# A change to a kernel

A Trainium2 kernel in raw Bass. Each change is traced through the code before it is run; then its result is given, and at the end why.

## The inputs

From the reference program:

~~~python
kernel_name = 'mk_adaln_d1_jaxref_r8_5e3a0b'
~~~

The reference program's inputs, by name, type and shape:

~~~text
L0_attn_x: float32 [4, 1024, 128]
L0_attn_W_q: float32 [128, 128]
L0_attn_W_k: float32 [128, 128]
L0_attn_W_v: float32 [128, 128]
L0_attn_W_o: float32 [128, 128]
L0_ffn_sg: float32 [352, 128]
L0_ffn_su: float32 [352, 128]
L0_ffn_sd: float32 [128, 352]
L0_ffn_rg: float32 [7, 352, 128]
L0_ffn_ru: float32 [7, 352, 128]
L0_ffn_rd: float32 [7, 128, 352]
L0_ffn_wr: float32 [7, 128]
L0_ffn_rb: float32 [7]
L0_c: float32 [4, 128]
L0_wmod: float32 [128, 768]
~~~

## The kernel

This version passes the check below. Parts that the changes do not touch are left out, as marked.

~~~python
from contextlib import ExitStack
import numpy as np
import concourse.bass as bass
from concourse import mybir
F32 = mybir.dt.float32
BF16 = mybir.dt.bfloat16
F32R = mybir.dt.float32r
ALU = mybir.AluOpType
ACT = mybir.ActivationFunctionType
AX = mybir.AxisListType
B, S, D = 4, 1024, 128
NH, DK = 16, 8
HQ = 4
NG = NH // HQ
NQ = B * NG
T = 128
TB = S // T
NT = B * TB
CH = 512
NP = 3
KR = NP * NP * DK
KM = KR + NP
VW = 32
NE, NI = 7, 352
EX = NE + 1
IC = [(0, 128), (128, 128), (256, 96)]
EPS = 1e-5
SCALE = float(DK) ** -0.5
LOW = -3.0e38
CG = CH // T
STEPS = [(c, k, max(0, k - CG * c) * T) for c in range(S // CH) for k in range(CG * (c + 1))]
NS = len(STEPS)
PIECES = []
for _h in range(HQ):
# ... lines 35 to 41 left out
NM = len(PIECES)
EARLY = NM // HQ
SLOTS = 3
STEP_COST, PIECE_COST = 60, 120
SHIFT_SLOT = (NS - 3) * SLOTS
RING = 3
# ... lines 48 to 52 left out
    slots, total = [], 0
    for s, (_, _, q0) in enumerate(STEPS):
# ... lines 55 to 57 left out
    scale = total / sum(PIECE_COST + x[3] for x in PIECES)
    plan, at = [], 0
    for kind, off, p in pieces + late:
        slot = next((s for end, s in slots if at < end), NS * SLOTS - 1)
# ... lines 62 to 71 left out
        out += [x for x in plan if x[0] == s]
    return out
def adaln_block(nc, x_d, wq_d, wk_d, wv_d, wo_d, sw_g_d, sw_u_d, sw_d_d, wr_d, rb_d, c_d, wmod_d,
                cos_d, sin_d, eye_d, tri_d, out_d):
    KPART = [0, 1, 2, 0, 1]
    qs_d = nc.dram_tensor("q_parts_scratch", [NQ, NP, DK * HQ, S], BF16, kind="Internal").ap()
    ks_d = nc.dram_tensor("k_parts_scratch", [NQ, len(KPART), DK * HQ, S], BF16, kind="Internal").ap()
    ctx = ExitStack()
    with ctx:
        def sb(name, shape, dt=F32, at=None):
            return (at or ctx).enter_context(nc.sbuf_tensor(name, shape, dt))
        def sem(name):
            return ctx.enter_context(nc.semaphore(name))
        xs = sb("xs", [T, NT, D])
        eye = sb("eye", [128, 128])
        wo = sb("wo", [D, D])
        gate_a = sb("gate_a", [128, B, D])
        gate_b = sb("gate_b", [128, B, D])
        mod1 = sb("mod1", [D, 2, B])
        mod2 = sb("mod2", [D, 2, B])
        xn = sb("xn", [T, NT, D])
        o_all = xn[:].rearrange("p t d -> p (t d)").rearrange("p (n k e) -> p n k e", n=NQ, k=TB)
# ... lines 94 to 98 left out
        rb = sb("rb", [128, NE])
        wr = sb("wr", [D, NE])
# ... lines 101 to 106 left out
        tri = sb("tri", [T, CH], at=att)
# ... lines 108 to 115 left out
        wq = sb("wq", [D, 2, D], at=pre)
        wk = sb("wk", [D, 2, D], at=pre)
        wv = sb("wv", [D, D], at=pre)
# ... lines 119 to 121 left out
        wmod = sb("wmod", [D, 6, D], at=pre)
        mag = sb("mag", [128, 2, B * D], at=pre)
        cos = sb("cos", [128, S], at=pre)
        sin = sb("sin", [128, S], at=pre)
# ... lines 126 to 130 left out
        moe = ctx
        h2_hi = sb("h2_hi", [D, NT * T], F32R, at=moe)
        h2_lo = sb("h2_lo", [D, NT * T], F32R, at=moe)
        w_raw = sb("w_raw", [D, 2, 2, NI], at=moe)
        w_hi = sb("w_hi", [D, EX, 2, NI], F32R, at=moe)
        w_lo = sb("w_lo", [D, EX, 2, NI], F32R, at=moe)
        wd = sb("wd", [128, EX, len(IC), D], at=moe)
        o_tile = sb("o_tile", [T, NT, D], at=moe)
        oT = sb("oT", [D, 2, CH], at=moe)
        att_o = sb("att_o", [T, 2, CH], at=moe)
        logit = sb("logit", [T, NT, NE], at=moe)
        prob = sb("prob", [T, NT, NE], at=moe)
        rank = sb("rank", [T, NT, NE], at=moe)
        beats = sb("beats", [T, NT, NE], at=moe)
        rsum = sb("rsum", [T, NT], at=moe)
        route = sb("route", [T, NT, NE], at=moe)
        sg = sb("sg", [128, 3, CH], at=moe)
        hid = sb("hid", [128, 2, len(IC), CH], at=moe)
        acc = sb("acc", [T, 2, CG, D], at=moe)
        ps = ctx.enter_context(nc.psum_tensor("ps", [128, 8, CH], F32))
        s_in0 = sem("s_in0")
        s_in = sem("s_in")
        s_x = [sem(f"s_x_row{b}") for b in range(B)]
        s_link = sem("s_link")
# ... lines 155 to 161 left out
        s_seen_act, s_seen_pool, s_seen_dve = sem("s_seen_act"), sem("s_seen_pool"), sem("s_seen_dve")
# ... lines 163 to 200 left out
        s_lg_free = sem("s_lg_free")
# ... lines 202 to 206 left out
        s_wlo = sem("s_wlo")
        s_wd = sem("s_wd")
        s_gu = sem("s_gu")
        s_silu = sem("s_silu")
        s_hid = sem("s_hid")
        s_dn = sem("s_dn")
        s_dn_free = sem("s_dn_free")
        s_res = sem("s_res")
        s_out = sem("s_out")
        block = ctx.enter_context(nc.Block())
        def quad(i, r):
            return 3 * i + r
        def third(i, r):
            return i + r // 3
        FULL = ring_plan(True, True, True)
        FIRST = ring_plan(False, True, True)
        PRE = [("max", 0, p) for p in range(NM)] + [("shift", 0, None)] + [("max", 1, p) for p in range(EARLY)]
# ... lines 224 to 226 left out
        RL = len(FULL)
# ... lines 228 to 249 left out
                    body(i, r)
            for r in (1, 2, 3):
                body(4, r)
        @block.sync
        def _(sp):
            for dst, src in ((c_t[:], c_d), (wmod[:], wmod_d.rearrange("k (j f) -> k j f", j=6)),
                             (eye[:], eye_d)):
                sp.dma_start(dst, src).then_inc(s_in0, 16)
            xv = x_d.rearrange("(t p) d -> p t d", p=T)
            for b in range(B):
                sp.dma_start(xs[:, b * TB:(b + 1) * TB, :], xv[:, b * TB:(b + 1) * TB, :]).then_inc(s_x[b], 16)
            for dst, src in ((wq[:], wq_d.rearrange("j k m -> k j m")), (wk[:], wk_d.rearrange("j k m -> k j m")),
                             (wv[:], wv_d), (cos[:], cos_d), (sin[:], sin_d), (wo[:], wo_d), (tri[:], tri_d),
                             (wr[:], wr_d), (rb[:], rb_d[0:1, :].to_broadcast((128, NE)))):
                sp.dma_start(dst, src).then_inc(s_in, 16)
            with sp.Fori(0, B) as b:
                for u in range(2):
                    for w, (scr, kept) in enumerate(((qs_d, range(NP)), (ks_d, KPART))):
                        sp.wait_ge(s_parts, (b * 2 + u) * 2 + w + 1)
                        for slot, p in enumerate(kept):
                            dst = scr[bass.ds(b * NG, NG), slot, :, u * CH:(u + 1) * CH]
# ... lines 271 to 279 left out
            def load_shift(i, r):
                m = r % 3
                sp.wait_ge(s_mparts, quad(i, r) + 1)
                for p in range(NP):
                    sp.dma_start(qa[m][KR + p:KR + p + 1, :].rearrange("o (a t) -> o a t", t=T),
                                 mparts[m][:, p, :]).then_inc(s_m_in[m], 16)
            for u in range(2):
                sp.wait_ge(s_spill[u], B * 16 * (NP + len(KPART)) + 16)
            sp.wait_ge(s_fill, 1)
            for r in range(2):
                load_quad(0, r)
            load_shift(0, 0)
            def body(i, r):
                n = quad(i, r)
                if not (isinstance(i, int) and n + 2 >= NQ):
                    if not (isinstance(i, int) and n == 0):
                        sp.wait_ge(s_scores, n * (2 * NS))
                    load_quad(i, r + 2)
                if not (isinstance(i, int) and n + 1 >= NQ):
                    load_shift(i, r + 1)
# ... lines 300 to 303 left out
            for e in range(EX):
                if e >= 2:
                    sp.wait_ge(s_wlo, e - 1)
                sp.dma_start(w_raw[:, e % 2, 0, :], sw_g_d[e, :, :]).then_inc(s_wraw[e % 2], 16)
                sp.dma_start(w_raw[:, e % 2, 1, :], sw_u_d[e, :, :]).then_inc(s_wraw[e % 2], 16)
            ov = out_d.rearrange("(t p) d -> p t d", p=T)
            with sp.Fori(0, B) as b:
                for u in range(2):
                    sp.wait_ge(s_res, b * 2 + u + 1)
                    sp.dma_start(ov[:, bass.ds(b * TB + u * CG, CG), :],
                                 xs[:, bass.ds(b * TB + u * CG, CG), :]).then_inc(s_out, 16)
            sp.wait_ge(s_out, 16 * 2 * B)
        @block.gpsimd
        def _(pool):
            for m in range(3):
                nc.gpsimd.memset(ka[m][64:KM, :], 1.0)
# ... lines 320 to 335 left out
            def body(i, r):
                n = quad(i, r)
                if not (isinstance(i, int) and n + 1 >= NQ):
                    if not (isinstance(i, int) and n == 0):
                        pool.wait_ge(s_pv, n * NS - (NS - 1))
                    values(i, r + 1)
                for s, (c, k, q0) in enumerate(STEPS):
                    if k < CG * c:
                        continue
                    pool.wait_ge(s_exp, n * (2 * NS) + 2 * (s + 1))
                    pool.sem_inc(s_seen_pool, 1)
                    p = probs[s % 4][:, :, 0:T]
                    nc.gpsimd.affine_select(out=p, in_=p, compare_op=ALU.is_ge, fill=0.0, base=0,
                                            pattern=[[0, HQ], [1, T]], channel_multiplier=-1).then_inc(s_mask, 1)
            quads(pool, body)
            for e in range(EX):
                pool.wait_ge(s_whi, e + 1)
                nc.gpsimd.tensor_tensor(w_lo[:, e, :, :], w_raw[:, e % 2, :, :], w_hi[:, e, :, :].bitcast(F32),
                                        ALU.subtract).then_inc(s_wlo, 1)
        @block.scalar
        def _(act):
            act.wait_ge(s_in0, 48)
            nc.scalar.activation(c_s[:], c_t[:], ACT.Silu).then_inc(s_csilu, 1)
            act.wait_ge(s_var, 1)
            nc.scalar.activation(rstd[:], rstd[:], ACT.Sqrt).then_inc(s_std, 1)
            act.wait_ge(s_mod, 1)
# ... lines 362 to 391 left out
            def body(i, r):
                n = quad(i, r)
                first = isinstance(i, int) and n == 0
                for s, (c, k, q0) in enumerate(STEPS):
                    if not (first and s < 4):
                        act.wait_ge(s_pv, n * NS + s - 3)
                    for h in range(2):
                        act.wait_ge(s_scores, n * (2 * NS) + 2 * s + h + 1)
                        nc.scalar.activation(probs[s % 4][:, 2 * h:2 * h + 2, 0:CH - q0], ps[:, 2 * h:2 * h + 2, q0:CH],
                                             ACT.Exp, scale=SCALE).then_inc(s_exp, 1)
                    if s == 1 and not first:
                        copy_out(i, r - 1, 1, None)
                    if s == 5:
                        copy_out(i, r, 0, None)
# ... lines 406 to 428 left out
            for e in range(EX // 2, EX):
                first_part(e)
            act.wait_ge(s_max7, 1)
            nc.scalar.activation(prob[:], logit[:], ACT.Exp).then_inc(s_exp7, 1)
            with act.Fori(0, B) as b:
                for u in range(2):
                    for e in range(EX):
                        for c, (i0, w) in enumerate(IC):
                            g = (b * 2 + u) * (EX * len(IC)) + e * len(IC) + c
                            act.wait_ge(s_gu, g + 1)
                            act.wait_ge(s_hid, g + 1)
                            nc.scalar.activation(sg[0:w, c, :], ps[0:w, 2 * c, :], ACT.Silu).then_inc(s_silu, 1)
        @block.vector
        def _(dve):
            chain = [0]
            def link(ins):
                chain[0] += 1
                ins.then_inc(s_link, 1)
                dve.wait_ge(s_link, chain[0])
            V = nc.vector
# ... lines 449 to 451 left out
            dve.sem_inc(s_gated, 2)
            dve.sem_inc(s_lg_free, 2)
            dve.sem_inc(s_hid, len(IC))
            dve.sem_inc(s_dn_free, 2)
            for u in range(2):
                dve.sem_inc(s_spill[u], 16)
            def tile_stats(t0, count):
                for j in range(count):
                    V.bn_stats(stats[:, bass.ds(t0 + j, 1), :].rearrange("p o s -> p (o s)"),
                               xs[:, bass.ds(t0 + j, 1), :].rearrange("p o s -> p (o s)"))
# ... lines 462 to 498 left out
                link(V.tensor_tensor(mag[:, 1, :], ps[:, bank, :], mag[:, 1, :], ALU.max))
                link(V.scalar_tensor_tensor(g[:].rearrange("p b d -> p (b d)"), mag[:, 0, :], -1.0, mag[:, 1, :],
                                            ALU.add, ALU.mult))
            dve.sem_inc(s_mod, 1)
            dve.wait_ge(s_in, 16 * 9)
            with dve.Fori(0, B) as b:
                for u in range(2):
                    n = b * 2 + u
                    dve.wait_ge(s_spill[u], b * (16 * (NP + len(KPART))) + 16)
                    part = [[qk_parts[:, u, w, p, :] for p in range(NP)] for w in range(2)]
                    ra = [rot[:, u, w, 0, :] for w in range(2)]
# ... lines 510 to 540 left out
            AUX = 7
# ... lines 542 to 612 left out
            def body(i, r):
                n = quad(i, r)
                plan = plan_of(i, r)
                lk = [0]
                first = isinstance(i, int) and n == 0
                lbase = l0 if first else n * AUX + (l0 - 2)
                rbase = ring_base(i, r)
                for k, (s, kind, off, what) in enumerate(plan):
                    if k and kind == "norm" and plan[k - 1][1] == "norm":
                        dve.wait_ge(s_ring_free, rbase + k)
                    dve.wait_ge(s_ring, rbase + (k + 1))
                    ring_item(i, r, k, kind, off, what, (lbase, lk))
                    if kind == "max" and what == NM - 1:
                        dve.wait_ge(s_ring_free, rbase + (k + 1))
                        full_max((r + off) % 3)
# ... lines 628 to 635 left out
            def tile_pair(b, u):
                return b * TB + u * CG
# ... lines 638 to 685 left out
                    V.tensor_tensor(beats[:, :, j + 1:NE], pj.to_broadcast((T, NT, NE - 1 - j)), prob[:, :, j + 1:NE], ALU.is_ge)
                link(V.memset(beats[:, :, j:j + 1], 0.0))
                link(V.tensor_tensor(rank[:], rank[:], beats[:], ALU.add))
            link(V.tensor_scalar(rank[:], rank[:], 1.5, None, ALU.is_lt))
            link(V.tensor_tensor(prob[:], prob[:], rank[:], ALU.mult))
            link(V.reduce_sum(rsum[:], prob[:], AX.X))
            link(V.reciprocal(rsum[:], rsum[:]))
            link(V.tensor_tensor(route[:], prob[:], rsum[:].unsqueeze(2).to_broadcast((T, NT, NE)), ALU.mult))
            base4 = chain[0]
            def gather(b, u, e):
                d = (b * 2 + u) * EX + e
                dve.wait_ge(s_dn, d + 1)
                src = ps[:, 6 + e % 2, :].rearrange("p (j d) -> p j d", j=CG)
                if e == 0:
                    V.tensor_copy(acc[:, u, :, :], src).then_inc(s_dn_free, 1)
                else:
                    dve.wait_ge(s_dn_free, d + 2)
                    for j in range(CG):
                        w = route[:, bass.ds(b * TB + (u * CG + j), 1), e - 1]
                        last = V.scalar_tensor_tensor(acc[:, u, j, :], src[:, j, :], w, acc[:, u, j, :],
                                                      ALU.mult, ALU.add)
                    last.then_inc(s_dn_free, 1)
            def finish(b, u):
                n = b * 2 + u
                dve.wait_ge(s_dn_free, (n + 1) * EX + 2)
                V.tensor_tensor(acc[:, u, :, :], acc[:, u, :, :], gate_b[:, bass.ds(b, 1), :].to_broadcast((T, CG, D)),
                                ALU.mult).then_inc(s_link, 1)
                dve.wait_ge(s_link, n + (base4 + 1))
                xt = xs[:, bass.ds(tile_pair(b, u), CG), :]
                V.tensor_tensor(xt, xt, acc[:, u, :, :], ALU.add).then_inc(s_res, 1)
            with dve.Fori(0, B) as b:
                for u in range(2):
                    for e in range(EX):
                        for c, (i0, w) in enumerate(IC):
                            g = (b * 2 + u) * (EX * len(IC)) + e * len(IC) + c
                            dve.wait_ge(s_silu, g + 1)
                            V.tensor_tensor(hid[0:w, e % 2, c, :], sg[0:w, c, :], ps[0:w, 2 * c + 1, :],
                                            ALU.mult).then_inc(s_hid, 1)
                        if e:
                            gather(b, u, e - 1)
                    gather(b, u, EX - 1)
                    finish(b, u)
        @block.tensor
        def _(pe):
            MM = nc.tensor.matmul
            pe.wait_ge(s_in0, 48)
            pe.wait_ge(s_csilu, 1)
            for k, j in enumerate((0, 1, 3, 4)):
                MM(ps[:, 0, k * B:(k + 1) * B], wmod[:, j, :], c_s[:], start=True, stop=True)
            pe.wait_ge(s_cb, 1)
            for bank, j in ((1, 2), (2, 5)):
                for b in range(B):
                    last = MM(ps[:, bank, b * D:(b + 1) * D], c_b[:, b, :], wmod[:, j, :], start=True, stop=True)
            last.then_inc(s_modps, 1)
            pe.wait_ge(s_mod, 1)
            pe.wait_ge(s_in, 16 * 9)
            for b in range(B):
                for u in range(2):
                    n = b * 2 + u
# ... lines 745 to 863 left out
                    for j in range(CG):
                        last = MM(ps[:, 6 + u, j * NE:(j + 1) * NE], hT[:, u, j * T:(j + 1) * T], wr[:], start=True, stop=True)
                    last.then_inc(s_lg, 1)
            pe.wait_ge(s_lg_free, 2 + 2 * B)
            pe.wait_ge(s_split2, 2 * B)
            pe.wait_ge(s_wlo, EX)
            pe.wait_ge(s_wd, 16 * len(IC))
            def down(b, u, e):
                d = (b * 2 + u) * EX + e
                pe.wait_ge(s_hid, (d + 2) * len(IC))
                pe.wait_ge(s_dn_free, d + 1)
                for j in range(CG):
                    for c, (i0, w) in enumerate(IC):
                        last = MM(ps[:, 6 + e % 2, j * D:(j + 1) * D], hid[0:w, e % 2, c, j * T:(j + 1) * T],
                                  wd[0:w, e, c, :], start=(c == 0), stop=(c == len(IC) - 1))
                last.then_inc(s_dn, 1)
            with pe.Fori(0, B) as b:
                for u in range(2):
                    cols = bass.ds((b * 2 + u) * CH, CH)
                    for e in range(EX):
                        d = (b * 2 + u) * EX + e
                        for c, (i0, w) in enumerate(IC):
                            pe.wait_ge(s_hid, d * len(IC) + c + 1)
                            for g in range(2):
                                trio = ((w_hi, h2_hi), (w_lo, h2_hi), (w_hi, h2_lo))
                                for k, (wt, ht) in enumerate(trio):
                                    last = MM(ps[0:w, 2 * c + g, :], wt[:, e, g, i0:i0 + w], ht[:, cols],
                                              start=(k == 0), stop=(k == 2))
                            last.then_inc(s_gu, 1)
                        if e:
                            down(b, u, e - 1)
                    down(b, u, EX - 1)
_INS = ["x", "wq", "wk", "wv", "wo", "gate", "up", "down", "wr", "rb", "c", "wmod", "cos", "sin", "eye", "tri"]
def kernel(L0_attn_x, L0_attn_W_q, L0_attn_W_k, L0_attn_W_v, L0_attn_W_o, L0_ffn_sg, L0_ffn_su, L0_ffn_sd,
           L0_ffn_rg, L0_ffn_ru, L0_ffn_rd, L0_ffn_wr, L0_ffn_rb, L0_c, L0_wmod):
    import concourse.bacc as bacc
# ... lines 900 to 905 left out
    def both(w):
        return np.stack([rows(w, False), rows(w, True)])
# ... lines 908 to 910 left out
    cos = np.cos(ang)[:, dim // 2].T
    sin = np.sin(ang)[:, dim // 2].T * np.where(dim % 2 == 0, -1.0, 1.0)[:, None]
    tri = np.zeros((T, CH), np.float32)
    tri[:, CH - T:] = np.where(np.arange(T)[None, :] > np.arange(T)[:, None], LOW, 0.0)
    def experts(shared, routed):
        return np.concatenate([np.asarray(shared)[None], np.asarray(routed)])
    vals = [
        np.asarray(L0_attn_x).reshape(B * S, D), both(L0_attn_W_q), both(L0_attn_W_k),
        np.asarray(L0_attn_W_v).T, np.asarray(L0_attn_W_o).T,
        experts(L0_ffn_sg, L0_ffn_rg).transpose(0, 2, 1), experts(L0_ffn_su, L0_ffn_ru).transpose(0, 2, 1),
        experts(L0_ffn_sd, L0_ffn_rd).transpose(0, 2, 1), np.asarray(L0_ffn_wr).T,
        np.asarray(L0_ffn_rb).reshape(1, NE), np.asarray(L0_c).T, np.asarray(L0_wmod),
        cos.astype(np.float32), sin.astype(np.float32), np.eye(128, dtype=np.float32), tri,
    ]
    nc = bacc.Bacc("TRN2", target_bir_lowering=False, num_devices=1)
    arrays, args = {}, []
    for name, a in zip(_INS, vals):
        a = np.ascontiguousarray(a)
        arrays[f"in_{name}"] = a
        args.append(nc.dram_tensor(f"in_{name}", a.shape, mybir.dt.from_np(a.dtype), kind="ExternalInput").ap())
    out = nc.dram_tensor("out", (B * S, D), F32, kind="ExternalOutput").ap()
# ... lines 932 to 935 left out
~~~

## The check

Each version is built for the chip and then run in the instruction-level simulator with its race detector on. The run must end, and the outputs must be finite and agree with the reference within bounds. A version can fail by a data race, a semaphore race, a deadlock, NaN or inf, wrong values, a read of memory that it has not written, or a refusal by the build. The simulator fills memory that was never written with NaN and refuses most reads of bytes that still belong to an earlier tile.

## Change 1, to the kernel above

~~~diff
--- before.py
+++ after.py
@@ -4,6 +4,7 @@
 from concourse import mybir
 F32 = mybir.dt.float32
 BF16 = mybir.dt.bfloat16
+I32 = mybir.dt.int32
 F32R = mybir.dt.float32r
 ALU = mybir.AluOpType
 ACT = mybir.ActivationFunctionType
@@ -28,6 +29,15 @@
 SCALE = float(DK) ** -0.5
 LOW = -3.0e38
 CG = CH // T
+TOP = 2
+ST = (TOP * B * S + NE * (T - 1)) // T
+RW = D + 2 * NE
+assert ST % 2 == 0
+CST, _at = {}, 0
+for _name, _w in (("before", T), ("ones", T), ("steps", NT), ("tiles", ST), ("token", NT), ("pad", RW)):
+    CST[_name] = (_at, _w)
+    _at += _w
+CSTW = _at
 STEPS = [(c, k, max(0, k - CG * c) * T) for c in range(S // CH) for k in range(CG * (c + 1))]
 NS = len(STEPS)
 PIECES = []
@@ -72,10 +82,12 @@
         out += [x for x in plan if x[0] == s]
     return out
 def adaln_block(nc, x_d, wq_d, wk_d, wv_d, wo_d, sw_g_d, sw_u_d, sw_d_d, wr_d, rb_d, c_d, wmod_d,
-                cos_d, sin_d, eye_d, tri_d, out_d):
+                cos_d, sin_d, eye_d, tri_d, cst_d, out_d):
     KPART = [0, 1, 2, 0, 1]
     qs_d = nc.dram_tensor("q_parts_scratch", [NQ, NP, DK * HQ, S], BF16, kind="Internal").ap()
     ks_d = nc.dram_tensor("k_parts_scratch", [NQ, len(KPART), DK * HQ, S], BF16, kind="Internal").ap()
+    slot_d = nc.dram_tensor("slot_rows_scratch", [ST * T, RW], F32, kind="Internal").ap()
+    y_d = nc.dram_tensor("routed_results_scratch", [TOP * B * S + T, D], F32, kind="Internal").ap()
     ctx = ExitStack()
     with ctx:
         def sb(name, shape, dt=F32, at=None):
@@ -87,6 +99,8 @@
         wo = sb("wo", [D, D])
         gate_a = sb("gate_a", [128, B, D])
         gate_b = sb("gate_b", [128, B, D])
+        mod2_rows = sb("mod2_rows", [128, 2, B, D])
+        cst = sb("cst", [128, CSTW])
         mod1 = sb("mod1", [D, 2, B])
         mod2 = sb("mod2", [D, 2, B])
         xn = sb("xn", [T, NT, D])
@@ -135,7 +149,8 @@
         w_hi = sb("w_hi", [D, EX, 2, NI], F32R, at=moe)
         w_lo = sb("w_lo", [D, EX, 2, NI], F32R, at=moe)
         wd = sb("wd", [128, EX, len(IC), D], at=moe)
-        o_tile = sb("o_tile", [T, NT, D], at=moe)
+        rows = sb("rows", [T, NT, RW], at=moe)
+        o_tile = rows[:, :, 0:D]
         oT = sb("oT", [D, 2, CH], at=moe)
         att_o = sb("att_o", [T, 2, CH], at=moe)
         logit = sb("logit", [T, NT, NE], at=moe)
@@ -143,10 +158,35 @@
         rank = sb("rank", [T, NT, NE], at=moe)
         beats = sb("beats", [T, NT, NE], at=moe)
         rsum = sb("rsum", [T, NT], at=moe)
-        route = sb("route", [T, NT, NE], at=moe)
-        sg = sb("sg", [128, 3, CH], at=moe)
-        hid = sb("hid", [128, 2, len(IC), CH], at=moe)
+        sel = sb("sel", [T, NT, NE], at=moe)
+        tot = sb("tot", [T, NT, NE], at=moe)
+        scan = sb("scan", [T, 2, NT, NE], at=moe)
+        reached = sb("reached", [T, NE, NT], at=moe)
+        tcount = sb("tcount", [T, NE], at=moe)
+        tend = sb("tend", [T, 2, NE], at=moe)
+        tbase = sb("tbase", [T, NE], at=moe)
+        passed = sb("passed", [1, ST, NE], at=moe)
+        expert_f = sb("expert_f", [1, ST], at=moe)
+        expert = sb("expert", [1, ST], I32, at=moe)
+        slot_f = sb("slot_f", [T, TOP, NT], at=moe)
+        slot = sb("slot", [T, TOP, NT], I32, at=moe)
         acc = sb("acc", [T, 2, CG, D], at=moe)
+        sg = sb("sg", [128, 2, NI], at=moe)
+        srow = sb("srow", [T, 2, RW], at=moe)
+        shared_only = ExitStack()
+        sgs = sb("sgs", [128, 3, CH], at=shared_only)
+        hid = sb("hid", [128, 2, len(IC), CH], at=shared_only)
+        shared_only.close()
+        h_hi = sb("h_hi", [D, 2, T], F32R, at=moe)
+        h_lo = sb("h_lo", [D, 2, T], F32R, at=moe)
+        hid_s = sb("hid_s", [T, 2, NI], at=moe)
+        hidT = sb("hidT", [128, 2, len(IC), T], at=moe)
+        y_s = sb("y_s", [T, 2, D], at=moe)
+        s_weight = sb("s_weight", [T, ST], at=moe)
+        s_dest_f = sb("s_dest_f", [T, ST], at=moe)
+        s_dest = sb("s_dest", [T, 2], I32, at=moe)
+        y_in = [h2_hi[:].bitcast(F32).rearrange("p (t d) -> p t d", t=NT),
+                h2_lo[:].bitcast(F32).rearrange("p (t d) -> p t d", t=NT)]
         ps = ctx.enter_context(nc.psum_tensor("ps", [128, 8, CH], F32))
         s_in0 = sem("s_in0")
         s_in = sem("s_in")
@@ -211,6 +251,27 @@
         s_hid = sem("s_hid")
         s_dn = sem("s_dn")
         s_dn_free = sem("s_dn_free")
+        s_shared = sem("s_shared")
+        s_sel = sem("s_sel")
+        s_prefix = sem("s_prefix")
+        s_slot = sem("s_slot")
+        s_pad_out = sem("s_pad_out")
+        s_scatter = sem("s_scatter")
+        s_srow = [sem(f"s_srow{j}") for j in range(2)]
+        s_rowT = sem("s_rowT")
+        s_meta = sem("s_meta")
+        s_h_hi = sem("s_h_hi")
+        s_h_lo = sem("s_h_lo")
+        s_sgu = sem("s_sgu")
+        s_ssilu = sem("s_ssilu")
+        s_shid = sem("s_shid")
+        s_shidT = sem("s_shidT")
+        s_hidT = sem("s_hidT")
+        s_sdn = sem("s_sdn")
+        s_y = sem("s_y")
+        s_dest_i = sem("s_dest_i")
+        s_y_out = [sem(f"s_y_out{j}") for j in range(2)]
+        s_y_in = [sem(f"s_y_in{b}") for b in range(B)]
         s_res = sem("s_res")
         s_out = sem("s_out")
         block = ctx.enter_context(nc.Block())
@@ -250,6 +311,22 @@
                     body(i, r)
             for r in (1, 2, 3):
                 body(4, r)
+        def slot_steps(eng, first, last, body):
+            for s in range(first, 2):
+                body(0, s)
+            with eng.Fori(1, ST // 2 - 2) as i:
+                for r in range(2):
+                    body(i, r)
+            for s in range(ST - 4, last + 1):
+                body(0, s)
+        def tile(i, r, lag):
+            t = 2 * i + (r - lag)
+            if isinstance(t, int) and not 0 <= t < ST:
+                return None
+            return t, (r - lag) % 2, i + (r - lag) // 2
+        def needs(eng, semaphore, value):
+            if not (isinstance(value, int) and value <= 0):
+                eng.wait_ge(semaphore, value)
         @block.sync
         def _(sp):
             for dst, src in ((c_t[:], c_d), (wmod[:], wmod_d.rearrange("k (j f) -> k j f", j=6)),
@@ -260,7 +337,7 @@
                 sp.dma_start(xs[:, b * TB:(b + 1) * TB, :], xv[:, b * TB:(b + 1) * TB, :]).then_inc(s_x[b], 16)
             for dst, src in ((wq[:], wq_d.rearrange("j k m -> k j m")), (wk[:], wk_d.rearrange("j k m -> k j m")),
                              (wv[:], wv_d), (cos[:], cos_d), (sin[:], sin_d), (wo[:], wo_d), (tri[:], tri_d),
-                             (wr[:], wr_d), (rb[:], rb_d[0:1, :].to_broadcast((128, NE)))):
+                             (wr[:], wr_d), (rb[:], rb_d[0:1, :].to_broadcast((128, NE))), (cst[:], cst_d)):
                 sp.dma_start(dst, src).then_inc(s_in, 16)
             with sp.Fori(0, B) as b:
                 for u in range(2):
@@ -289,6 +366,10 @@
             for r in range(2):
                 load_quad(0, r)
             load_shift(0, 0)
+            pad0, _ = CST["pad"]
+            sp.wait_ge(s_in, 16 * 10)
+            sp.dma_start(slot_d.rearrange("(t p) c -> p t c", p=T),
+                         cst[:, pad0:pad0 + RW].unsqueeze(1).to_broadcast((T, ST, RW))).then_inc(s_pad_out, 16)
             def body(i, r):
                 n = quad(i, r)
                 if not (isinstance(i, int) and n + 2 >= NQ):
@@ -306,12 +387,25 @@
                     sp.wait_ge(s_wlo, e - 1)
                 sp.dma_start(w_raw[:, e % 2, 0, :], sw_g_d[e, :, :]).then_inc(s_wraw[e % 2], 16)
                 sp.dma_start(w_raw[:, e % 2, 1, :], sw_u_d[e, :, :]).then_inc(s_wraw[e % 2], 16)
+            sp.wait_ge(s_scatter, 16 * TOP * NT)
+            def load_rows(i, r):
+                at = tile(i, r, -3)
+                if at:
+                    t, j, times = at
+                    needs(sp, s_rowT, t - 1)
+                    needs(sp, s_meta, t - 1)
+                    sp.dma_start(srow[:, j, :], slot_d[bass.ds(t * T, T), :]).then_inc(s_srow[j], 16)
+            slot_steps(sp, -3, ST - 4, load_rows)
+            yv = y_d[0:TOP * B * S, :].rearrange("(k t p) d -> k p t d", k=TOP, p=T)
+            for j in range(2):
+                sp.wait_ge(s_y_out[j], 16 * (ST // 2) + 16)
+            for b in range(B):
+                for k in range(TOP):
+                    sp.dma_start(y_in[k][:, b * TB:(b + 1) * TB, :], yv[k, :, b * TB:(b + 1) * TB, :]).then_inc(s_y_in[b], 16)
             ov = out_d.rearrange("(t p) d -> p t d", p=T)
-            with sp.Fori(0, B) as b:
-                for u in range(2):
-                    sp.wait_ge(s_res, b * 2 + u + 1)
-                    sp.dma_start(ov[:, bass.ds(b * TB + u * CG, CG), :],
-                                 xs[:, bass.ds(b * TB + u * CG, CG), :]).then_inc(s_out, 16)
+            for n in range(2 * B):
+                sp.wait_ge(s_res, n + 1)
+                sp.dma_start(ov[:, n * CG:(n + 1) * CG, :], xs[:, n * CG:(n + 1) * CG, :]).then_inc(s_out, 16)
             sp.wait_ge(s_out, 16 * 2 * B)
         @block.gpsimd
         def _(pool):
@@ -352,6 +446,31 @@
                 pool.wait_ge(s_whi, e + 1)
                 nc.gpsimd.tensor_tensor(w_lo[:, e, :, :], w_raw[:, e % 2, :, :], w_hi[:, e, :, :].bitcast(F32),
                                         ALU.subtract).then_inc(s_wlo, 1)
+            pool.wait_ge(s_pad_out, 16)
+            pool.wait_ge(s_slot, 1)
+            for t in range(NT):
+                for k in range(TOP):
+                    nc.gpsimd.indirect_dma_start(slot_d, bass.IndirectOffsetOnAxis(ap=slot[:, k, t:t + 1], axis=0),
+                                                 rows[:, t, :], None).then_inc(s_scatter, 16)
+            def slot_step(i, r):
+                at = tile(i, r, -1)
+                if at:
+                    t, j, times = at
+                    pool.wait_ge(s_srow[j], 16 * times + 16)
+                    e = pool.value_load(expert[0:1, bass.ds(t, 1)], min_val=0, max_val=NE - 1)
+                    nc.gpsimd.tensor_copy(s_weight[:, bass.ds(t, 1)], srow[:, j, bass.ds(D + e, 1)])
+                    nc.gpsimd.tensor_copy(s_dest_f[:, bass.ds(t, 1)], srow[:, j, bass.ds(D + NE + e, 1)]).then_inc(s_meta, 1)
+                at = tile(i, r, 2)
+                if at:
+                    t, j, times = at
+                    pool.wait_ge(s_y_out[j], 16 * times + 16)
+                    nc.gpsimd.tensor_copy(s_dest[:, j:j + 1], s_dest_f[:, bass.ds(t, 1)]).then_inc(s_dest_i, 1)
+                    pool.wait_ge(s_dest_i, t + 1)
+                    pool.wait_ge(s_y, t + 1)
+                    pool.sem_inc(s_seen_pool, 1)
+                    nc.gpsimd.indirect_dma_start(y_d, bass.IndirectOffsetOnAxis(ap=s_dest[:, j:j + 1], axis=0),
+                                                 y_s[:, j, :], None).then_inc(s_y_out[j], 16)
+            slot_steps(pool, -1, ST + 1, slot_step)
         @block.scalar
         def _(act):
             act.wait_ge(s_in0, 48)
@@ -432,12 +551,41 @@
             nc.scalar.activation(prob[:], logit[:], ACT.Exp).then_inc(s_exp7, 1)
             with act.Fori(0, B) as b:
                 for u in range(2):
-                    for e in range(EX):
-                        for c, (i0, w) in enumerate(IC):
-                            g = (b * 2 + u) * (EX * len(IC)) + e * len(IC) + c
-                            act.wait_ge(s_gu, g + 1)
-                            act.wait_ge(s_hid, g + 1)
-                            nc.scalar.activation(sg[0:w, c, :], ps[0:w, 2 * c, :], ACT.Silu).then_inc(s_silu, 1)
+                    for c, (i0, w) in enumerate(IC):
+                        g = (b * 2 + u) * len(IC) + c
+                        act.wait_ge(s_gu, g + 1)
+                        act.wait_ge(s_hid, g + 1)
+                        nc.scalar.activation(sgs[0:w, c, :], ps[0:w, 2 * c, :], ACT.Silu).then_inc(s_silu, 1)
+            def slot_step(i, r):
+                at = tile(i, r, -1)
+                if at:
+                    t, j, _ = at
+                    act.wait_ge(s_rowT, t + 1)
+                    needs(act, s_sgu, t - 1)
+                    nc.scalar.activation(h_hi[:, j, :], ps[:, 0, 0:T], ACT.Copy).then_inc(s_h_hi, 1)
+                at = tile(i, r, 2)
+                if at:
+                    t, j, times = at
+                    act.wait_ge(s_sdn, t + 1)
+                    act.wait_ge(s_meta, t + 1)
+                    act.wait_ge(s_y_out[j], 16 * times + 16)
+                    act.sem_inc(s_seen_act, 1)
+                    nc.scalar.activation(y_s[:, j, :], ps[:, 6, 0:D], ACT.Copy, scale=s_weight[:, bass.ds(t, 1)]).then_inc(s_y, 1)
+                at = tile(i, r, 0)
+                if at:
+                    t, j, _ = at
+                    act.wait_ge(s_sgu, t + 1)
+                    needs(act, s_shid, t - 1)
+                    nc.scalar.activation(sg[:, j, :], ps[:, 1 + 2 * j, 0:NI], ACT.Silu).then_inc(s_ssilu, 1)
+                at = tile(i, r, 1)
+                if at:
+                    t, j, _ = at
+                    act.wait_ge(s_shidT, t + 1)
+                    needs(act, s_sdn, t - 1)
+                    nc.scalar.activation(hidT[:, j, 0:2, :], ps[:, 5, 0:2 * T].rearrange("p (c t) -> p c t", c=2), ACT.Copy)
+                    w = IC[2][1]
+                    nc.scalar.activation(hidT[0:w, j, 2, :], ps[0:w, 5, 2 * T:3 * T], ACT.Copy).then_inc(s_hidT, 1)
+            slot_steps(act, -1, ST + 1, slot_step)
         @block.vector
         def _(dve):
             chain = [0]
@@ -452,9 +600,10 @@
             dve.sem_inc(s_gated, 2)
             dve.sem_inc(s_lg_free, 2)
             dve.sem_inc(s_hid, len(IC))
-            dve.sem_inc(s_dn_free, 2)
+            dve.sem_inc(s_dn_free, 1)
             for u in range(2):
                 dve.sem_inc(s_spill[u], 16)
+                dve.sem_inc(s_y_out[u], 16)
             def tile_stats(t0, count):
                 for j in range(count):
                     V.bn_stats(stats[:, bass.ds(t0 + j, 1), :].rearrange("p o s -> p (o s)"),
@@ -499,8 +648,10 @@
                 link(V.tensor_tensor(mag[:, 1, :], ps[:, bank, :], mag[:, 1, :], ALU.max))
                 link(V.scalar_tensor_tensor(g[:].rearrange("p b d -> p (b d)"), mag[:, 0, :], -1.0, mag[:, 1, :],
                                             ALU.add, ALU.mult))
+            link(V.tensor_copy(mod2_rows[:, 0, :, :], ps[:, 3, :].rearrange("p (b d) -> p b d", b=B)))
+            link(V.tensor_scalar(mod2_rows[:, 1, :, :], ps[:, 4, :].rearrange("p (b d) -> p b d", b=B), 1.0, None, ALU.add))
             dve.sem_inc(s_mod, 1)
-            dve.wait_ge(s_in, 16 * 9)
+            dve.wait_ge(s_in, 16 * 10)
             with dve.Fori(0, B) as b:
                 for u in range(2):
                     n = b * 2 + u
@@ -686,45 +837,95 @@
                     V.tensor_tensor(beats[:, :, j + 1:NE], pj.to_broadcast((T, NT, NE - 1 - j)), prob[:, :, j + 1:NE], ALU.is_ge)
                 link(V.memset(beats[:, :, j:j + 1], 0.0))
                 link(V.tensor_tensor(rank[:], rank[:], beats[:], ALU.add))
-            link(V.tensor_scalar(rank[:], rank[:], 1.5, None, ALU.is_lt))
-            link(V.tensor_tensor(prob[:], prob[:], rank[:], ALU.mult))
+            V.tensor_scalar(sel[:], rank[:], TOP - 0.5, None, ALU.is_lt).then_inc(s_sel, 1)
+            dve.wait_ge(s_sel, 1)
+            for b in range(B):
+                V.tensor_tensor(rows[:, b * TB:(b + 1) * TB, 0:D], xn[:, b * TB:(b + 1) * TB, :],
+                                mod2_rows[:, 1, b:b + 1, :].to_broadcast((T, TB, D)), ALU.mult)
+            link(V.tensor_tensor(prob[:], prob[:], sel[:], ALU.mult))
+            for b in range(B):
+                V.tensor_tensor(rows[:, b * TB:(b + 1) * TB, 0:D], rows[:, b * TB:(b + 1) * TB, 0:D],
+                                mod2_rows[:, 0, b:b + 1, :].to_broadcast((T, TB, D)), ALU.add)
             link(V.reduce_sum(rsum[:], prob[:], AX.X))
             link(V.reciprocal(rsum[:], rsum[:]))
-            link(V.tensor_tensor(route[:], prob[:], rsum[:].unsqueeze(2).to_broadcast((T, NT, NE)), ALU.mult))
+            V.tensor_tensor(rows[:, :, D:D + NE], prob[:], rsum[:].unsqueeze(2).to_broadcast((T, NT, NE)), ALU.mult)
+            def table(name, p=128):
+                at, w = CST[name]
+                return cst[0:p, at:at + w]
+            V.scalar_tensor_tensor(rows[:, :, D + NE:RW], rank[:], float(B * S),
+                                   table("token").unsqueeze(2).to_broadcast((T, NT, NE)), ALU.mult, ALU.add)
+            dve.wait_ge(s_prefix, 1)
+            before = ps[:, 2, 0:NT * NE].rearrange("p (t e) -> p t e", t=NT)
+            total = ps[:, 2, NT * NE:2 * NT * NE].rearrange("p (t e) -> p t e", t=NT)
+            V.tensor_copy(tot[:], total)
+            link(V.tensor_copy(scan[:, 0, :, :], total))
+            cur, step = 0, 1
+            while step < NT:
+                V.tensor_copy(scan[:, 1 - cur, 0:step, :], scan[:, cur, 0:step, :])
+                link(V.tensor_tensor(scan[:, 1 - cur, step:NT, :], scan[:, cur, step:NT, :],
+                                     scan[:, cur, 0:NT - step, :], ALU.add))
+                cur, step = 1 - cur, 2 * step
+            incl = scan[:, cur, :, :]
+            link(V.tensor_tensor(reached[:], incl[:, NT - 1, :].unsqueeze(2).to_broadcast((T, NE, NT)),
+                                 table("steps").unsqueeze(1).to_broadcast((T, NE, NT)), ALU.is_gt))
+            link(V.reduce_sum(tcount[:], reached[:], AX.X))
+            link(V.tensor_copy(tend[:, 0, :], tcount[:]))
+            cur_e, step = 0, 1
+            while step < NE:
+                V.tensor_copy(tend[:, 1 - cur_e, 0:step], tend[:, cur_e, 0:step])
+                link(V.tensor_tensor(tend[:, 1 - cur_e, step:NE], tend[:, cur_e, step:NE],
+                                     tend[:, cur_e, 0:NE - step], ALU.add))
+                cur_e, step = 1 - cur_e, 2 * step
+            end = tend[:, cur_e, :]
+            link(V.tensor_tensor(tbase[:], end, tcount[:], ALU.subtract))
+            link(V.tensor_scalar(tbase[:], tbase[:], float(T), None, ALU.mult))
+            link(V.tensor_tensor(tot[:], incl, tot[:], ALU.subtract))
+            link(V.tensor_tensor(tot[:], tot[:], before, ALU.add))
+            link(V.tensor_tensor(tot[:], tot[:], tbase[:].unsqueeze(1).to_broadcast((T, NT, NE)), ALU.add))
+            for k in range(TOP):
+                link(V.tensor_scalar(sel[:], rank[:], float(k), None, ALU.is_equal))
+                link(V.tensor_tensor(beats[:], sel[:], tot[:], ALU.mult))
+                link(V.reduce_sum(slot_f[:, k, :], beats[:], AX.X))
+            V.tensor_copy(slot[:], slot_f[:])
+            link(V.tensor_tensor(passed[:], table("tiles", 1).unsqueeze(2).to_broadcast((1, ST, NE)),
+                                 end[0:1, :].unsqueeze(1).to_broadcast((1, ST, NE)), ALU.is_ge))
+            link(V.reduce_sum(expert_f[:], passed[:], AX.X))
+            V.tensor_scalar(expert[:], expert_f[:], float(NE - 1), None, ALU.min).then_inc(s_slot, 1)
             base4 = chain[0]
-            def gather(b, u, e):
-                d = (b * 2 + u) * EX + e
-                dve.wait_ge(s_dn, d + 1)
-                src = ps[:, 6 + e % 2, :].rearrange("p (j d) -> p j d", j=CG)
-                if e == 0:
-                    V.tensor_copy(acc[:, u, :, :], src).then_inc(s_dn_free, 1)
-                else:
-                    dve.wait_ge(s_dn_free, d + 2)
-                    for j in range(CG):
-                        w = route[:, bass.ds(b * TB + (u * CG + j), 1), e - 1]
-                        last = V.scalar_tensor_tensor(acc[:, u, j, :], src[:, j, :], w, acc[:, u, j, :],
-                                                      ALU.mult, ALU.add)
-                    last.then_inc(s_dn_free, 1)
-            def finish(b, u):
-                n = b * 2 + u
-                dve.wait_ge(s_dn_free, (n + 1) * EX + 2)
-                V.tensor_tensor(acc[:, u, :, :], acc[:, u, :, :], gate_b[:, bass.ds(b, 1), :].to_broadcast((T, CG, D)),
-                                ALU.mult).then_inc(s_link, 1)
-                dve.wait_ge(s_link, n + (base4 + 1))
-                xt = xs[:, bass.ds(tile_pair(b, u), CG), :]
-                V.tensor_tensor(xt, xt, acc[:, u, :, :], ALU.add).then_inc(s_res, 1)
             with dve.Fori(0, B) as b:
                 for u in range(2):
-                    for e in range(EX):
-                        for c, (i0, w) in enumerate(IC):
-                            g = (b * 2 + u) * (EX * len(IC)) + e * len(IC) + c
-                            dve.wait_ge(s_silu, g + 1)
-                            V.tensor_tensor(hid[0:w, e % 2, c, :], sg[0:w, c, :], ps[0:w, 2 * c + 1, :],
-                                            ALU.mult).then_inc(s_hid, 1)
-                        if e:
-                            gather(b, u, e - 1)
-                    gather(b, u, EX - 1)
-                    finish(b, u)
+                    n = b * 2 + u
+                    for c, (i0, w) in enumerate(IC):
+                        dve.wait_ge(s_silu, n * len(IC) + c + 1)
+                        V.tensor_tensor(hid[0:w, u, c, :], sgs[0:w, c, :], ps[0:w, 2 * c + 1, :], ALU.mult).then_inc(s_hid, 1)
+                    dve.wait_ge(s_dn, n + 1)
+                    V.tensor_tensor(acc[:, u, :, :], ps[:, 6, :].rearrange("p (j d) -> p j d", j=CG),
+                                    gate_b[:, bass.ds(b, 1), :].to_broadcast((T, CG, D)), ALU.mult).then_inc(s_dn_free, 1)
+                    dve.wait_ge(s_dn_free, n + 2)
+                    xt = xs[:, bass.ds(tile_pair(b, u), CG), :]
+                    V.tensor_tensor(xt, xt, acc[:, u, :, :], ALU.add).then_inc(s_shared, 1)
+            def slot_step(i, r):
+                at = tile(i, r, -1)
+                if at:
+                    t, j, _ = at
+                    dve.wait_ge(s_h_hi, t + 1)
+                    V.tensor_tensor(h_lo[:, j, :], ps[:, 0, 0:T], h_hi[:, j, :].bitcast(F32), ALU.subtract).then_inc(s_h_lo, 1)
+                at = tile(i, r, 0)
+                if at:
+                    t, j, _ = at
+                    dve.wait_ge(s_ssilu, t + 1)
+                    needs(dve, s_shidT, t - 1)
+                    V.tensor_tensor(hid_s[:, j, :], sg[:, j, :], ps[:, 2 + 2 * j, 0:NI], ALU.mult).then_inc(s_shid, 1)
+            slot_steps(dve, -1, ST + 1, slot_step)
+            dve.wait_ge(s_shared, 2 * B)
+            for n in range(2 * B):
+                b, ts = n // 2, slice(n * CG, (n + 1) * CG)
+                if n % 2 == 0:
+                    dve.wait_ge(s_y_in[b], 16 * TOP)
+                link(V.tensor_tensor(acc[:, n % 2, :, :], y_in[0][:, ts, :], y_in[1][:, ts, :], ALU.add))
+                link(V.tensor_tensor(acc[:, n % 2, :, :], acc[:, n % 2, :, :], gate_b[:, b:b + 1, :].to_broadcast((T, CG, D)),
+                                     ALU.mult))
+                V.tensor_tensor(xs[:, ts, :], xs[:, ts, :], acc[:, n % 2, :, :], ALU.add).then_inc(s_res, 1)
         @block.tensor
         def _(pe):
             MM = nc.tensor.matmul
@@ -733,12 +934,12 @@
             for k, j in enumerate((0, 1, 3, 4)):
                 MM(ps[:, 0, k * B:(k + 1) * B], wmod[:, j, :], c_s[:], start=True, stop=True)
             pe.wait_ge(s_cb, 1)
-            for bank, j in ((1, 2), (2, 5)):
+            for bank, j in ((1, 2), (2, 5), (3, 3), (4, 4)):
                 for b in range(B):
                     last = MM(ps[:, bank, b * D:(b + 1) * D], c_b[:, b, :], wmod[:, j, :], start=True, stop=True)
             last.then_inc(s_modps, 1)
             pe.wait_ge(s_mod, 1)
-            pe.wait_ge(s_in, 16 * 9)
+            pe.wait_ge(s_in, 16 * 10)
             for b in range(B):
                 for u in range(2):
                     n = b * 2 + u
@@ -864,36 +1065,81 @@
                     for j in range(CG):
                         last = MM(ps[:, 6 + u, j * NE:(j + 1) * NE], hT[:, u, j * T:(j + 1) * T], wr[:], start=True, stop=True)
                     last.then_inc(s_lg, 1)
-            pe.wait_ge(s_lg_free, 2 + 2 * B)
+            pe.wait_ge(s_sel, 1)
+            for name, at in (("before", 0), ("ones", 1)):
+                c0, w = CST[name]
+                last = MM(ps[:, 2, at * NT * NE:(at + 1) * NT * NE], cst[:, c0:c0 + w],
+                          sel[:].rearrange("p t e -> p (t e)"), start=True, stop=True)
+            last.then_inc(s_prefix, 1)
+            pe.wait_ge(s_slot, 1)
             pe.wait_ge(s_split2, 2 * B)
-            pe.wait_ge(s_wlo, EX)
+            pe.wait_ge(s_wlo, 1)
             pe.wait_ge(s_wd, 16 * len(IC))
-            def down(b, u, e):
-                d = (b * 2 + u) * EX + e
-                pe.wait_ge(s_hid, (d + 2) * len(IC))
-                pe.wait_ge(s_dn_free, d + 1)
+            def gate_up(b, u):
+                n = b * 2 + u
+                cols = bass.ds(n * CH, CH)
+                for c, (i0, w) in enumerate(IC):
+                    pe.wait_ge(s_hid, n * len(IC) + c + 1)
+                    for g in range(2):
+                        trio = ((w_hi, h2_hi), (w_lo, h2_hi), (w_hi, h2_lo))
+                        for k, (wt, ht) in enumerate(trio):
+                            last = MM(ps[0:w, 2 * c + g, :], wt[:, 0, g, i0:i0 + w], ht[:, cols],
+                                      start=(k == 0), stop=(k == 2))
+                    last.then_inc(s_gu, 1)
+            def down(n, u):
+                pe.wait_ge(s_hid, (n + 2) * len(IC))
+                pe.wait_ge(s_dn_free, n + 1)
                 for j in range(CG):
                     for c, (i0, w) in enumerate(IC):
-                        last = MM(ps[:, 6 + e % 2, j * D:(j + 1) * D], hid[0:w, e % 2, c, j * T:(j + 1) * T],
-                                  wd[0:w, e, c, :], start=(c == 0), stop=(c == len(IC) - 1))
+                        last = MM(ps[:, 6, j * D:(j + 1) * D], hid[0:w, u, c, j * T:(j + 1) * T],
+                                  wd[0:w, 0, c, :], start=(c == 0), stop=(c == len(IC) - 1))
                 last.then_inc(s_dn, 1)
             with pe.Fori(0, B) as b:
                 for u in range(2):
-                    cols = bass.ds((b * 2 + u) * CH, CH)
-                    for e in range(EX):
-                        d = (b * 2 + u) * EX + e
-                        for c, (i0, w) in enumerate(IC):
-                            pe.wait_ge(s_hid, d * len(IC) + c + 1)
-                            for g in range(2):
-                                trio = ((w_hi, h2_hi), (w_lo, h2_hi), (w_hi, h2_lo))
-                                for k, (wt, ht) in enumerate(trio):
-                                    last = MM(ps[0:w, 2 * c + g, :], wt[:, e, g, i0:i0 + w], ht[:, cols],
-                                              start=(k == 0), stop=(k == 2))
-                            last.then_inc(s_gu, 1)
-                        if e:
-                            down(b, u, e - 1)
-                    down(b, u, EX - 1)
-_INS = ["x", "wq", "wk", "wv", "wo", "gate", "up", "down", "wr", "rb", "c", "wmod", "cos", "sin", "eye", "tri"]
+                    gate_up(b, u)
+                    down(b * 2 + u, u)
+            pe.wait_ge(s_shared, 2 * B)
+            pe.wait_ge(s_wlo, EX)
+            def expert_of(t):
+                return pe.value_load(expert[0:1, bass.ds(t, 1)], min_val=0, max_val=NE - 1)
+            def slot_step(i, r):
+                at = tile(i, r, -1)
+                if at:
+                    t, j, times = at
+                    pe.wait_ge(s_srow[j], 16 * times + 16)
+                    needs(pe, s_h_lo, t)
+                    nc.tensor.transpose(ps[:, 0, 0:T], srow[:, j, 0:D], eye[:]).then_inc(s_rowT, 1)
+                at = tile(i, r, 0)
+                if at:
+                    t, j, _ = at
+                    e = expert_of(t)
+                    pe.wait_ge(s_h_lo, t + 1)
+                    needs(pe, s_shid, t - 1)
+                    for k, (ht, wt) in enumerate(((h_hi, w_hi), (h_hi, w_lo), (h_lo, w_hi))):
+                        for g in range(2):
+                            last = MM(ps[:, 1 + 2 * j + g, 0:NI], ht[:, j, :], wt[:, bass.ds(e + 1, 1), g, :],
+                                      start=(k == 0), stop=(k == 2))
+                    last.then_inc(s_sgu, 1)
+                at = tile(i, r, 2)
+                if at:
+                    t, j, _ = at
+                    e = expert_of(t)
+                    pe.wait_ge(s_hidT, t + 1)
+                    needs(pe, s_y, t)
+                    for c, (i0, w) in enumerate(IC):
+                        last = MM(ps[:, 6, 0:D], hidT[0:w, j, c, :], wd[0:w, bass.ds(e + 1, 1), c, :],
+                                  start=(c == 0), stop=(c == len(IC) - 1))
+                    last.then_inc(s_sdn, 1)
+                at = tile(i, r, 1)
+                if at:
+                    t, j, _ = at
+                    pe.wait_ge(s_shid, t + 1)
+                    needs(pe, s_hidT, t)
+                    for c, (i0, w) in enumerate(IC):
+                        last = nc.tensor.transpose(ps[0:w, 5, c * T:(c + 1) * T], hid_s[:, j, i0:i0 + w], eye[:])
+                    last.then_inc(s_shidT, 1)
+            slot_steps(pe, -1, ST + 1, slot_step)
+_INS = ["x", "wq", "wk", "wv", "wo", "gate", "up", "down", "wr", "rb", "c", "wmod", "cos", "sin", "eye", "tri", "cst"]
 def kernel(L0_attn_x, L0_attn_W_q, L0_attn_W_k, L0_attn_W_v, L0_attn_W_o, L0_ffn_sg, L0_ffn_su, L0_ffn_sd,
            L0_ffn_rg, L0_ffn_ru, L0_ffn_rd, L0_ffn_wr, L0_ffn_rb, L0_c, L0_wmod):
     import concourse.bacc as bacc
@@ -912,6 +1158,11 @@
     sin = np.sin(ang)[:, dim // 2].T * np.where(dim % 2 == 0, -1.0, 1.0)[:, None]
     tri = np.zeros((T, CH), np.float32)
     tri[:, CH - T:] = np.where(np.arange(T)[None, :] > np.arange(T)[:, None], LOW, 0.0)
+    cst = {"before": np.arange(T)[:, None] < np.arange(T)[None, :], "ones": np.ones((T, T)),
+           "steps": np.tile(T * np.arange(NT), (T, 1)), "tiles": np.tile(np.arange(ST), (T, 1)),
+           "token": np.arange(T)[:, None] + T * np.arange(NT)[None, :],
+           "pad": np.concatenate([np.zeros((T, D + NE)), TOP * B * S + np.tile(np.arange(T)[:, None], (1, NE))], axis=1)}
+    cst = np.concatenate([cst[name] for name in CST], axis=1).astype(np.float32)
     def experts(shared, routed):
         return np.concatenate([np.asarray(shared)[None], np.asarray(routed)])
     vals = [
@@ -920,7 +1171,7 @@
         experts(L0_ffn_sg, L0_ffn_rg).transpose(0, 2, 1), experts(L0_ffn_su, L0_ffn_ru).transpose(0, 2, 1),
         experts(L0_ffn_sd, L0_ffn_rd).transpose(0, 2, 1), np.asarray(L0_ffn_wr).T,
         np.asarray(L0_ffn_rb).reshape(1, NE), np.asarray(L0_c).T, np.asarray(L0_wmod),
-        cos.astype(np.float32), sin.astype(np.float32), np.eye(128, dtype=np.float32), tri,
+        cos.astype(np.float32), sin.astype(np.float32), np.eye(128, dtype=np.float32), tri, cst,
     ]
     nc = bacc.Bacc("TRN2", target_bir_lowering=False, num_devices=1)
     arrays, args = {}, []
~~~

### Trace

1. The hunks, in order.
 - Constants: I32, TOP=2, ST=(8192+889)//128=70, RW=142, and CST, 532 columns wide.
 - DRAM: `slot_d` [8960, 142], `y_d` [8320, 128].
 - SBUF: `mod2_rows`, `cst`, `rows` (with `o_tile` as its view), routing tables, `sg`, `srow`, a closed stack `shared_only` (`sgs`, `hid`), then `h_hi`, `h_lo`, `hid_s`, `hidT`, `y_s`, `s_weight`, `s_dest_f`, `s_dest`; `y_in` views h2.
 - Twenty new semaphore names, `slot_steps`, `tile`, `needs`.
 - SP: loads `cst`, pads `slot_d`, loads `srow` and `y_in`, stores the output in an unrolled loop.
 - Pool: scatter to `slot_d`, metadata copies, scatter to `y_d`.
 - ACT and DVE: shared expert only, then slot steps; DVE also routing. PE: banks 3 and 4 for modulation, prefix matmuls in bank 2, shared expert, slot steps. Host: `cst`.

2. Tile count and loops. ST=70 is even and bounds the sum of ceil(c_e/128). `Fori(1, 33)` runs s=2..65, and the tail starts at 66. With lag -3, s=-3 gives t=0, j=0, times=0, and s=66 gives t=69. With lag 2, i=1 and r=1 give t=1, j=1, times=0. The last y scatter is s=71, t=69. The indices close.

3. Modulation. PE writes banks 3 and 4 before `s_modps`; DVE copies both in linked instructions before `s_mod`, and PE continues after `pe.wait_ge(s_mod, 1)`. The waits at 16*10 match ten loads on `s_in`. Closed.

4. Routing. PE reads `sel` after `s_sel`, filling columns 0:224 and 224:448 of bank 2, inside 512. DVE rewrites `sel` only after `s_prefix`. Each prefix step has one PSUM input at most. Scan strides 1 to 16 cover 32 tiles, and 1, 2, 4 cover seven experts. `reached` counts ceil(c/128), `tbase` is the exclusive end times 128, and the slot is tbase + (incl - tot) + before. `s_slot` sits on the last DVE instruction, after `slot` and the rows are written. Closed.

5. Shared expert counts. `s_hid` starts at 3. Gate/up for n=0 waits 1, 2, 3. `down` waits (n+2)*3, which is 6 after three products. For n=7 it waits 27 = 3+24. `s_dn_free` starts at 1: PE waits n+1, DVE waits n+2. Before DVE rewrites `hid[..., u, ...]` for n+2 it has waited `s_dn` at n+1. The phase is sound by itself.

6. Slot pipeline for a middle step s=10.
 - PE transposes tile 11 after `s_h_lo` 11, multiplies tile 10 after `s_h_lo` 11, runs down 8 after `s_hidT` 9, and transposes hidden 9 after `s_shid` 10.
 - ACT does h_hi 11, y 8, silu 10, hidT 9. DVE does h_lo 11 and product 10.
 - Each wait points to an earlier item of another queue, so no cycle appears. Bank 0 is read by ACT, then by DVE after `s_h_hi`, and rewritten after `s_h_lo`. Closed.

7. Does Pool read `s_dest_f` without waiting on its own write at the tail? At s=70, t=68 was written at s=67, and Pool never waits on `s_meta`. At s=68 it waits `s_dest_i` for a copy issued after the metadata of tile 69. Each Q7 core runs its share of successive instructions in turn and both copies use the same partitions, so that completion covers the earlier writes. Closed.

8. What do the buffers after `shared_only.close()` lie on? Offsets are taken from the start of that stack.
 - `sgs` takes 3*512*4 = 6144 bytes, so 0..6144. `hid` takes 12288, so 6144..18432.
 - Reusing the space: `h_hi` 0..1024, `h_lo` ..2048, `hid_s` ..4864, `hidT` ..7936, `y_s` ..8960, `s_weight` 8960..9240, `s_dest_f` 9248..9528, `s_dest` after it.
 - `s_weight` begins 2816 bytes into `hid`, which is u=0, c=1, column 192. A few bytes of allocation padding do not move it out of `hid`.

9. Is the first write of each ordered after the shared phase?
 - `h_hi`: ACT waits `s_rowT`, whose first increment follows PE's `pe.wait_ge(s_shared, 2 * B)`. Ordered. `h_lo`, `hid_s`, `hidT` and `y_s` follow from it.
 - `s_weight` and `s_dest_f`: Pool executes `pool.wait_ge(s_srow[j], 16 * times + 16)`, the value load of `expert`, then `nc.gpsimd.tensor_copy(s_weight[:, bass.ds(t, 1)], ...)`. For t=0 the wait is 16 on `s_srow[0]`.
 - SP issues that load after `sp.wait_ge(s_scatter, 16 * TOP * NT)`. For t=0 and t=1, `needs(sp, s_rowT, t - 1)` and the one on `s_meta` have value -1 or 0 and emit nothing.
 - The scatters wait only on `s_pad_out` and `s_slot`, after Pool's `s_wlo` loop. None of these follows `s_shared`.

10. Could `s_slot` order it in another way? The shared phase begins with `pe.wait_ge(s_slot, 1)`, the same event that releases the scatters, so the two run side by side. DVE writes `hid[0:128, 0, 1, :]` for even n, and PE reads it in `down`. Pool's copies for tiles 0 and 1 write bytes 8960..8968 and 9248..9256 of the same partitions. No wait leads from those accesses to Pool's copies, or back. If Pool is early, its values land in `hid` or are replaced by products, so the result is also at risk. Only tile 2 onward is guarded, through `s_rowT`. The suspicion stands.

11. Remaining places. Pad rows of different tiles share `y_d` rows 8192+p. The scatter of t waits only for t-2 on its own semaphore, so two adjacent tiles with padding at the same p can write one row unordered. The Trainium skill's DMA page (DMA: Bandwidth & Descriptors) says that two DMAs through the same engine are not ordered. It depends on the routing and adds a second possible race, harmless to the values since those rows are never loaded back.

12. Space. The printed post-attention buffers and the constants total about 204,000 bytes before the left-out declarations, against roughly 212,992. The left-out lines prevent a full sum, so a refusal stays a smaller risk. `o_tile` is now a strided view whose users are partly left out, another small risk. The matmul operand `wt[:, bass.ds(e + 1, 1), g, :]` keeps a size-1 dimension, with the element count matching.

13. Weighing. The ordering gap of steps 8 to 10 exists on every schedule: Pool's first metadata copies alias `hid` and depend only on the scatter, while DVE and PE still use `hid`. It ranks above the pad-row race, which needs particular routing, and above any changed values, which need particular timing. The forecast is a data race in SBUF between `s_weight`/`s_dest_f` and `hid`.

Verdict before the run: it fails with a data race (chance of passing: 8 in 100).

### Result

The version failed with a data race.

~~~text
RaceCondition: Single-core race (core 0)
WRITE(s_weight) without proper synchronization with prior op READ(hid) which is PE instruction #2897, but this WRITE is only synchronized with PE instructions through #2694.
Prior Instruction I-7531 :  PE Matmult out=[dt.float32@ps_set+3200:[[4096, 128], [1, 128]]] in=[dt.float32@wd_set+128:[[3072, 128], [1, 128]], dt.float32@hid_set+640:[[3072, 128], [1, 128]]] start_tensor_calc=False stop_tensor_calc=False tile_size=(128, 128) tile_position=(0, 0) 
Current Instruction I-950 :  PL TensorCopy out=[dt.float32@s_weight_set:[[70, 128], [1, 1]]] in=[dt.float32@srow_set:R[Pool_tmp_955][[284, 128], [1, 1]]] 
~~~

## Trying a fix

Steps 8 to 10 found this fault. The current write is Pool's copy into `s_weight`; PE instruction #2897 is the prior `down` read of `hid`, at its element 640. Pool is synchronized with PE only through #2694. Pool's slot pipeline has to wait on `s_shared`.

~~~diff
--- before.py
+++ after.py
@@ -471,4 +471,5 @@
                     nc.gpsimd.indirect_dma_start(y_d, bass.IndirectOffsetOnAxis(ap=s_dest[:, j:j + 1], axis=0),
                                                  y_s[:, j, :], None).then_inc(s_y_out[j], 16)
+            pool.wait_ge(s_shared, 2 * B)
             slot_steps(pool, -1, ST + 1, slot_step)
         @block.scalar
~~~

`s_shared` reaches 8 only after DVE's last product and its wait for the last `s_dn`, so all accesses to `hid` precede Pool's copies. Pool has finished `s_wlo` and issued its row scatters by then, so the shared phase can proceed and no cycle forms. No increment of `s_shared` remains uncounted. The main remaining risk is the pad-row overlap of adjacent `y_d` scatters in step 11, which the first fault may have hidden. Chance of passing: 75 in 100.

The patched version stopped with an error in the simulator.

~~~text
RuntimeError: Attempt to update semaphore #194 s_y_out0 in software dma but it must start at 0 and instead its value is 16
~~~

### A second try, on top of the first

The run shows that the race on `hid` no longer stops it: execution now reaches the first `y_d` scatter, where a second fault was hidden. The message says that a software DMA may update `s_y_out0` only if that semaphore starts at 0, and it holds 16. Change 1 put it there with `dve.sem_inc(s_y_out[u], 16)`, a free credit for each buffer. SP, ACT and Pool waits add 16 for it. The scatter of index `times` needs exactly `times` earlier scatters on its semaphore, so the repair drops the credit and the 16 in all three waits. `s_scatter`, the other software-DMA semaphore printed, has no credit. The pad-row overlap of step 11 is also mended: tile t waits for t-1, whose semaphore then holds 16*(times+j).

~~~diff
--- before.py
+++ after.py
@@ -399,5 +399,5 @@
             yv = y_d[0:TOP * B * S, :].rearrange("(k t p) d -> k p t d", k=TOP, p=T)
             for j in range(2):
-                sp.wait_ge(s_y_out[j], 16 * (ST // 2) + 16)
+                sp.wait_ge(s_y_out[j], 16 * (ST // 2))
             for b in range(B):
                 for k in range(TOP):
@@ -464,8 +464,9 @@
                 if at:
                     t, j, times = at
-                    pool.wait_ge(s_y_out[j], 16 * times + 16)
+                    needs(pool, s_y_out[j], 16 * times)
                     nc.gpsimd.tensor_copy(s_dest[:, j:j + 1], s_dest_f[:, bass.ds(t, 1)]).then_inc(s_dest_i, 1)
                     pool.wait_ge(s_dest_i, t + 1)
                     pool.wait_ge(s_y, t + 1)
+                    needs(pool, s_y_out[1 - j], 16 * (times + j))
                     pool.sem_inc(s_seen_pool, 1)
                     nc.gpsimd.indirect_dma_start(y_d, bass.IndirectOffsetOnAxis(ap=s_dest[:, j:j + 1], axis=0),
@@ -570,5 +571,5 @@
                     act.wait_ge(s_sdn, t + 1)
                     act.wait_ge(s_meta, t + 1)
-                    act.wait_ge(s_y_out[j], 16 * times + 16)
+                    needs(act, s_y_out[j], 16 * times)
                     act.sem_inc(s_seen_act, 1)
                     nc.scalar.activation(y_s[:, j, :], ps[:, 6, 0:D], ACT.Copy, scale=s_weight[:, bass.ds(t, 1)]).then_inc(s_y, 1)
@@ -605,5 +606,4 @@
             for u in range(2):
                 dve.sem_inc(s_spill[u], 16)
-                dve.sem_inc(s_y_out[u], 16)
             def tile_stats(t0, count):
                 for j in range(count):
~~~

Both `s_y_out` semaphores now start at 0 and only the scatters raise them. Each takes 35 scatters, so SP's final wait of 560 is met exactly. At i=1 the waits for tile 0 have value 0 and pass at once; later ones ask only for scatters already issued, so no cycle forms. Chaining adjacent scatters also orders their pad rows. The remaining risk is a fault in the later part of the pipeline or in the output values, which no run has reached. Chance of passing: 79 in 100.

The patched version passed the check.

The passing run shows both reported faults gone. It does not test the chaining of adjacent `y_d` scatters alone, and the patched version was not run on a chip. The two tries together cure both faults. They give up overlap between Pool's first metadata copies and the shared expert, and between adjacent scatters. "later ones ask only for scatters already issued" is false for ACT, which can wait before Pool issues tile t-2's scatter.

## Why change 1 failed

A buffer laid on a closed stack's bytes needs its first writer ordered after the last use of the old one; that follows from the reuse itself. Before the change `hid` was placed at `moe`, which is `ctx` and stays open, so nothing later shared its bytes. Only PE waited on `s_shared` before its slot steps.

The second rule is that a semaphore must be 0 when a software DMA first uses it; the Trainium skill's DMA page (DMA: Bandwidth & Descriptors) states it for any DMA. The message reports it for a software DMA, one that Pool issues. `s_spill` also starts with a credit of 16, and its counts fit SP's DMAs, whose lines are left out; the check passes with that credit. Before the change no `s_y_out` existed.

A chip is exposed to the first fault too: the Trainium skill's architecture page calls unsynchronised concurrent access to the same memory a real hazard. Corrupted `hid` or weights would depend on timing (not run).

The trace in hindsight. The forecast was right about the first fault, and steps 8 to 10 decided it. The trace missed the second one: no step asks what `s_y_out` holds when its first DMA uses it. Step 1 is false at "Twenty new semaphore names": the diff adds 21 names, 18 single semaphores and three lists, for 26 semaphores. No run shows whether the pad-row overlap of step 11 would be reported: the first two stopped before two scatters to `y_d` had run, and the patched version orders adjacent scatters. Step 12's space doubt rested on left-out declarations; this version was built and simulated, so the build did not refuse it.

To carry over. When a change closes an allocation scope so that later tiles reuse its bytes, compute which new tile lies on which old one, and find for each tile's first writer the wait, direct or through other engines, that orders it after the last use of the old tile. Check the first trips separately where a helper drops waits with values of zero or less. Check also that every semaphore a software DMA, one that Pool issues, raises is 0 at its first DMA; the simulator's message enforces this.
